# A change to a kernel

A Trainium2 kernel in raw Bass. Each change is traced through the code before it is run; then its result is given, and at the end why.

## The inputs

From the reference program:

~~~python
kernel_name = 'mk_adj_resnorm_d2_adj_r2_c0c3eb'
_drawn_inputs = setup_inputs
def setup_inputs(seed: int=0):
    np.random.seed(seed)
    _w = jnp.asarray
    def _rec_inputs():
        import jax
        import jax.numpy as jnp
        _gk = jax.random.key(seed)
        x = -8.776e-05 + 1 * jax.random.normal(jax.random.fold_in(_gk, 1), (4096, 128), jnp.float32)
        _a = jax.random.bernoulli(jax.random.fold_in(_gk, 2), 0.000976562, (4096, 4096))
        _a = jnp.logical_or(_a, jnp.eye(4096, dtype=bool))
        _af = _a.astype(jnp.float32)
        _af = _af * jax.random.uniform(jax.random.fold_in(_gk, 3), (4096, 4096), jnp.float32, 0.05, 1)
        adj = _af
        return (x, adj)
    x, adj = _rec_inputs()
    def _L0_gnn_setup():
        import jax, jax.numpy as jnp
        import numpy as np
        N = 10000
        D = 128
        F = 128
        K = F // 8
        key = jax.random.key(seed)
        k1, k2, k3, k4, k5 = jax.random.split(key, 5)
        h = jax.random.normal(k1, (N, D), dtype=jnp.float32)
        adj = jax.random.uniform(k2, (N, N), dtype=jnp.float32)
        W1 = jax.random.normal(k3, (D, K), dtype=jnp.float32) * 0.05
        W2 = jax.random.normal(k4, (K, D, F), dtype=jnp.float32) * 0.05
        b = jax.random.normal(k5, (K, F), dtype=jnp.float32) * 0.05
        return {'h': h, 'adj': adj, 'W1': W1, 'W2': W2, 'b': b}
    _L0_gnn_all = _L0_gnn_setup()
    _L0_gnn_in = {k: v for k, v in _L0_gnn_all.items() if k in ('W1', 'W2', 'b')}
    del _L0_gnn_all
    def _L1_gnn_setup():
        import jax, jax.numpy as jnp
        import numpy as np
        N = 4096
        D = 128
        CUTOFF = 1.0
        MU = 1.0
        SIGMA = 0.5
        def sensitivity(r, mu, sigma):
            return jnp.exp(-(1.0 / r - 1.0 / mu) ** 2 / (2.0 * sigma * sigma))
        key = jax.random.key(seed)
        k_z, k_d, k_w = jax.random.split(key, 3)
        z = jax.random.normal(k_z, (N, D), dtype=jnp.float32)
        dist_matrix = jax.random.uniform(k_d, (N, N), dtype=jnp.float32) * 2.0 + 0.05
        W = jax.random.normal(k_w, (D, D), dtype=jnp.float32)
        B = jnp.zeros((D,), dtype=jnp.float32)
        return {'z': z, 'dist_matrix': dist_matrix, 'W': W, 'B': B}
    _L1_gnn_all = _L1_gnn_setup()
    _L1_gnn_in = {k: v for k, v in _L1_gnn_all.items() if k in ('W', 'B')}
    del _L1_gnn_all
    return {'x': x, 'adj': adj, 'L0_gnn_W1': _L0_gnn_in['W1'], 'L0_gnn_W2': _L0_gnn_in['W2'], 'L0_gnn_b': _L0_gnn_in['b'], 'L1_gnn_W': _L1_gnn_in['W'], 'L1_gnn_B': _L1_gnn_in['B']}
def setup_inputs(seed=0):
    import zlib
    import numpy as np
    out = dict(_drawn_inputs(seed))
    spreads = {'L1_gnn_B': (0.0, 0.592)}
    factors = {}
    for name, (base, spread) in spreads.items():
        noise = np.random.default_rng([zlib.crc32(name.encode()), seed]).standard_normal(out[name].shape)
        drawn = base * np.exp(spread * noise) if base else spread * noise
        out[name] = jnp.asarray(drawn.astype(out[name].dtype))
    for name, factor in factors.items():
        out[name] = (out[name] * factor).astype(out[name].dtype)
    return out
~~~

## The kernel

This version passes the check below.

~~~python
from contextlib import ExitStack
import concourse.bass as bass
from concourse import mybir
F32 = mybir.dt.float32
F32R = mybir.dt.float32r
ALU = mybir.AluOpType
ACT = mybir.ActivationFunctionType
P = 128
CH = 4
BW = CH * P
EPS = 1e-5
TINY = 2.0 ** -60
ROW_RING = 4
WT_RING = 8
LATE_SLOTS = 2
L1_BANKS = 4
HW_BANKS = (4, 2)
COL_LAG = 12
SPLIT = (1, 3, 5, 7)
SPLIT_FIRST = (3, 5, 7)
SPLIT_LEAD = 2
DVE_SQUARED = (1, 3, 5, 6, 7)
FIRST_EVEN = 6
LAST_EVEN = 58
LAST_STEPS = (66, 67, 69, 70, 72, 73)
def at_least(engine, semaphore, count):
    if count > 0:
        engine.wait_ge(semaphore, count)
def block_of(tensor, index):
    return tensor[:, bass.ds(index * BW, BW)]
def flat(tile):
    return tile.rearrange("p c n -> p (c n)")
def gnn_kernel(nc, adjT, xT, W1, W1T, W2, b0, W, B, outT):
    NB = adjT.shape[0]
    K = W1.shape[1]
    D = xT.shape[0]
    N = NB * BW
    KG = CH
    QUARTERS = K // KG
    HALF = CH // 2
    GROUPS = HALF * QUARTERS
    STEPS = HALF * K
    FOLDS = HALF * (K.bit_length() - 1)
    TILES = NB * NB
    assert D == P and xT.shape[1] == N and HALF == 2 and NB == WT_RING
    def exp_step(m):
        if m < FIRST_EVEN:
            return 2 * m
        return m + COL_LAG - 5 if m < LAST_EVEN else LAST_STEPS[m - LAST_EVEN]
    def is_split(i):
        return i % NB in (SPLIT if i >= NB else SPLIT_FIRST)
    def on_dve(m):
        if m < FIRST_EVEN or m >= LAST_EVEN:
            return m >= LAST_EVEN
        return m % NB in DVE_SQUARED
    split_tiles = [i for i in range(TILES) if is_split(i)]
    dve_tiles = [m for m in range(TILES) if on_dve(m)]
    act_tiles = [m for m in range(TILES) if not on_dve(m)]
    STEP_COUNT = TILES + COL_LAG + 1
    masks_at = {}
    exps_at = {}
    for m in range(TILES):
        masks_at.setdefault(exp_step(m) - 1, []).append(m)
        exps_at.setdefault(exp_step(m), []).append(m)
    with ExitStack() as ctx:
        def sb(name, shape, dt=F32, stack=ctx):
            return stack.enter_context(nc.sbuf_tensor(name, shape, dt))
        def psum(name, shape, stack=ctx):
            return stack.enter_context(nc.psum_tensor(name, shape, F32))
        def sem(name):
            return ctx.enter_context(nc.semaphore(name))
        x0 = sb("x0", [P, NB * CH, P])
        if SPLIT:
            x0_hi = sb("x0_hi", [P, len(SPLIT) * CH, P], F32R)
            x0_lo = sb("x0_lo", [P, len(SPLIT) * CH, P], F32R)
        sumT = sb("sumT", [P, N])
        row_in = [sb(f"row_in_{s}", [P, CH, BW]) for s in range(ROW_RING)]
        wt = [sb(f"wt_{s}", [P, CH, BW]) for s in range(WT_RING - LATE_SLOTS)]
        x_row = sb("x_row", [P, 2, BW])
        W_sb = sb("W_sb", [P, P])
        W1_sb = sb("W1_sb", [P, K])
        W1T_sb = sb("W1T_sb", [K, P])
        b0_sb = sb("b0_sb", [K, P])
        W1b = sb("W1b", [P, P])
        B_sb = sb("B_sb", [P, CH, P])
        mean_w = sb("mean_w", [P, P])
        centre_w = sb("centre_w", [P, P])
        with ExitStack() as first:
            W2_in = sb("W2_in", [P, K, P], F32, first)
            W2_hi = sb("W2_hi", [P, K, P], F32R, first)
            W2_lo = sb("W2_lo", [P, K, P], F32R, first)
            x_in = sb("x_in", [P, 2, BW], F32, first)
            x_hi = sb("x_hi", [P, 2, BW], F32R, first)
            x_lo = sb("x_lo", [P, 2, BW], F32R, first)
            prods = sb("prods", [P, HALF, K, P], F32, first)
            node = sb("node", [P, 2, CH, K], F32, first)
            part_acc = sb("part_acc", [P, HALF, P], F32, first)
        if SPLIT:
            adj_hi = [sb(f"adj_hi_{s}", [P, CH, BW], F32R) for s in range(2)]
            adj_lo = [sb(f"adj_lo_{s}", [P, CH, BW], F32R) for s in range(2)]
        wt += [sb(f"wt_{s}", [P, CH, BW]) for s in range(WT_RING - LATE_SLOTS, WT_RING)]
        y = sb("y", [P, BW])
        sq = sb("sq", [P, 2, BW])
        rstd = sb("rstd", [P, 2, BW])
        x1T = y
        msg = sb("msg", [P, 2, CH, P])
        acc_ps = psum("acc_ps", [P, 2, BW])
        node_ps = [acc_ps[:, s, 0:CH * K] for s in range(2)]
        with ExitStack() as first:
            hw_ps = [psum(f"hw_ps_{half}", [P, banks, KG, P], first) for half, banks in enumerate(HW_BANKS)]
        l1_ps = psum("l1_ps", [P, L1_BANKS, BW])
        yc_ps = psum("yc_ps", [P, BW])
        var_ps = psum("var_ps", [P, BW])
        w1b_ps = var_ps[:, 0:P]
        msg_ps = var_ps.rearrange("p (c f) -> p c f", f=P)
        yc2_ps = [acc_ps[:, j % 2, :] if j < NB - 2 else l1_ps[:, j % 2, :] for j in range(NB)]
        var2_ps = [yc_ps, var_ps]
        const_in = sem("const_in")
        w1_in = sem("w1_in")
        w2_in = [sem(f"w2_in_{q}") for q in range(QUARTERS)]
        x_in_sem = [sem(f"x_in_{s}") for s in range(2)]
        x_row_in = [sem(f"x_row_in_{s}") for s in range(2)]
        row_tile_in = [sem(f"row_tile_in_{s}") for s in range(ROW_RING)]
        wt_in = [sem(f"wt_in_{s}") for s in range(WT_RING)]
        mean_w_filled = sem("mean_w_filled")
        centre_w_filled = sem("centre_w_filled")
        w1b_made = sem("w1b_made")
        w1b_copied = sem("w1b_copied")
        w2_hi_made = sem("w2_hi_made")
        w2_lo_made = sem("w2_lo_made")
        x_hi_made = sem("x_hi_made")
        x_lo_made = sem("x_lo_made")
        node_made = sem("node_made")
        node_copied = sem("node_copied")
        hw_made = [sem(f"hw_made_{h}") for h in range(2)]
        prods_made = sem("prods_made")
        fold_step = sem("fold_step")
        sum_step = sem("sum_step")
        x0_hi_made = sem("x0_hi_made")
        x0_lo_made = sem("x0_lo_made")
        adj_hi_made = sem("adj_hi_made")
        adj_lo_made = sem("adj_lo_made")
        row_tile_done = sem("row_tile_done")
        acc_done = sem("acc_done")
        y_made = sem("y_made")
        yc_made = sem("yc_made")
        sq_made = sem("sq_made")
        var_made = sem("var_made")
        ln_var_made = sem("ln_var_made")
        rstd_made = sem("rstd_made")
        x1_made = sem("x1_made")
        x1_added = sem("x1_added")
        msg_made = sem("msg_made")
        msg_copied = sem("msg_copied")
        mask_made = sem("mask_made")
        ln_made = sem("ln_made")
        inv_made = sem("inv_made")
        dve_square_made = sem("dve_square_made")
        act_square_made = sem("act_square_made")
        wts_made = sem("wts_made")
        col_tile_done = sem("col_tile_done")
        sum_added = sem("sum_added")
        yc2_made = sem("yc2_made")
        sq2_made = sem("sq2_made")
        var2_made = sem("var2_made")
        ln_var2_made = sem("ln_var2_made")
        rstd2_made = sem("rstd2_made")
        out_made = sem("out_made")
        out_stored = sem("out_stored")
        CONSTS = 4 * 16
        block = ctx.enter_context(nc.Block())
        def load_W2(queue, q):
            ks = slice(q * KG, (q + 1) * KG)
            queue.dma_start(W2_in[:, ks, :], W2[:, ks, :]).then_inc(w2_in[q], 16)
        @block.sync
        def _(sp):
            def load_row_tile(i):
                before = i - ROW_RING
                if before >= 0 and is_split(before):
                    sp.wait_ge(adj_lo_made, split_tiles.index(before) + 1)
                elif before >= 0:
                    sp.wait_ge(row_tile_done, before + 1)
                sp.dma_start(row_in[i % ROW_RING][:, :, :], adjT[i // NB, i % NB]).then_inc(row_tile_in[i % ROW_RING], 16)
            def load_wt(t):
                at_least(sp, col_tile_done, t - WT_RING + 1)
                sp.dma_start(wt[t % WT_RING][:, :, :], adjT[t % NB, t // NB]).then_inc(wt_in[t % WT_RING], 16)
            def load_x_row(r):
                at_least(sp, y_made, r - 1)
                sp.dma_start(x_row[:, r % 2, :], block_of(xT, r)).then_inc(x_row_in[r % 2], 16)
            def load_x(g):
                at_least(sp, x_lo_made, g - 1)
                at_least(sp, node_made, g - 1)
                sp.dma_start(x_in[:, g % 2, :], block_of(xT, g)).then_inc(x_in_sem[g % 2], 16)
            load_x(0)
            for q in range(1, QUARTERS):
                load_W2(sp, q)
            load_x(1)
            sp.dma_start(W1T_sb[:, :], W1T).then_inc(const_in, 16)
            sp.dma_start(b0_sb[:, :], b0).then_inc(const_in, 16)
            sp.dma_start(W_sb[:, :], W).then_inc(const_in, 16)
            sp.dma_start(B_sb[:, :, :], B).then_inc(const_in, 16)
            load_x_row(0)
            for g in (2, 3):
                load_x(g)
            for i in range(ROW_RING):
                load_row_tile(i)
            for t in range(WT_RING - LATE_SLOTS):
                load_wt(t)
            for g in range(4, NB):
                load_x(g)
            sp.wait_ge(sum_step, NB * STEPS)
            sp.wait_ge(fold_step, NB * FOLDS)
            for t in range(WT_RING - LATE_SLOTS, WT_RING):
                load_wt(t)
            for i in range(TILES + COL_LAG):
                if i % NB == 1 and i // NB + 1 < NB:
                    load_x_row(i // NB + 1)
                if i + ROW_RING < TILES:
                    load_row_tile(i + ROW_RING)
                t = i - COL_LAG
                if t >= 0 and t + WT_RING < TILES:
                    load_wt(t + WT_RING)
            for j in range(NB):
                sp.wait_ge(out_made, j + 1)
                sp.dma_start(block_of(outT, j), block_of(sumT, j)).then_inc(out_stored, 16)
            sp.wait_ge(out_stored, 16 * NB)
        @block.tensor
        def _(pe):
            def node_product(g):
                s = g % 2
                pe.wait_ge(x_in_sem[s], 16 * (g // 2 + 1))
                at_least(pe, node_copied, g - 1)
                for c in range(CH):
                    mm = pe.matmul(node_ps[s][:, c * K:(c + 1) * K], x_in[:, s, c * P:(c + 1) * P], W1_sb[:, :],
                                   start=True, stop=True)
                mm.then_inc(node_made, 1)
            def hidden(g):
                s = g % 2
                pe.wait_ge(x_lo_made, g + 1)
                for n in range(GROUPS):
                    for half in range(2):
                        banks = HW_BANKS[half]
                        if half == 0:
                            c, q = n % 2, n // 2
                            at_least(pe, sum_step, g * STEPS + (n - banks) // 2 * 2 * KG + 2 * KG)
                        else:
                            c, q = HALF + n // QUARTERS, n % QUARTERS
                            at_least(pe, prods_made, g * GROUPS + n + 1 - banks)
                        if g == 0:
                            pe.wait_ge(w2_lo_made, q + 1)
                        out = hw_ps[half][:, n % banks, :, :]
                        nodes = slice(c * P, (c + 1) * P)
                        ks = slice(q * KG, (q + 1) * KG)
                        pe.matmul(out, x_hi[:, s, nodes], W2_hi[:, ks, :], start=True, stop=False)
                        pe.matmul(out, x_hi[:, s, nodes], W2_lo[:, ks, :], start=False, stop=False)
                        pe.matmul(out, x_lo[:, s, nodes], W2_hi[:, ks, :], start=False,
                                  stop=True).then_inc(hw_made[half], 1)
                    if n == GROUPS // 2 - 1 and g + 1 < NB:
                        node_product(g + 1)
            def row_tile(i):
                r, g = i // NB, i % NB
                acc = acc_ps[:, r % 2, :]
                if g == 0:
                    at_least(pe, y_made, r - 1)
                if is_split(i):
                    n = split_tiles.index(i)
                    pe.wait_ge(x0_lo_made, SPLIT.index(g) + 1)
                    pe.wait_ge(adj_lo_made, n + 1)
                    hi, lo = adj_hi[n % 2], adj_lo[n % 2]
                    for c in range(CH):
                        k = SPLIT.index(g) * CH + c
                        pe.matmul(acc, x0_hi[:, k, :], hi[:, c, :], start=(g == 0 and c == 0), stop=False)
                        pe.matmul(acc, x0_hi[:, k, :], lo[:, c, :], start=False, stop=False)
                        mm = pe.matmul(acc, x0_lo[:, k, :], hi[:, c, :], start=False, stop=False)
                else:
                    if r == 0:
                        pe.wait_ge(sum_step, (g + 1) * STEPS)
                        pe.wait_ge(fold_step, (g + 1) * FOLDS)
                    pe.wait_ge(row_tile_in[i % ROW_RING], 16 * (i // ROW_RING + 1))
                    for c in range(CH):
                        mm = pe.matmul(acc, x0[:, g * CH + c, :], row_in[i % ROW_RING][:, c, :],
                                       start=(g == 0 and c == 0), stop=False)
                mm.then_inc(row_tile_done, 1)
            def node_bias(r):
                pe.wait_ge(x_row_in[r % 2], 16 * (r // 2 + 1))
                if r == 0:
                    pe.wait_ge(w1b_copied, 1)
                pe.matmul(acc_ps[:, r % 2, :], W1b[:, :], x_row[:, r % 2, :], start=False, stop=True).then_inc(acc_done, 1)
            def centre(r):
                pe.wait_ge(y_made, r + 1)
                if r == 0:
                    pe.wait_ge(centre_w_filled, 2)
                pe.matmul(yc_ps[:, :], centre_w[:, :], y[:, :], start=True, stop=True).then_inc(yc_made, 1)
            def variance(r):
                pe.wait_ge(sq_made, r + 1)
                at_least(pe, msg_copied, r)
                pe.matmul(var_ps[:, :], mean_w[:, :], sq[:, 0, :], start=True, stop=True).then_inc(var_made, 1)
            def messages(r):
                pe.wait_ge(x1_made, r + 1)
                pe.wait_ge(ln_var_made, r + 1)
                for c in range(CH):
                    mm = pe.matmul(msg_ps[:, c, :], x1T[:, c * P:(c + 1) * P], W_sb[:, :], start=True, stop=True)
                mm.then_inc(msg_made, 1)
            def col_tile(t):
                c, j = t // NB, t % NB
                if j == 0:
                    pe.wait_ge(msg_copied, c + 1)
                at_least(pe, sum_added, t - L1_BANKS + 1)
                pe.wait_ge(wts_made, t + 1)
                for k in range(CH):
                    mm = pe.matmul(l1_ps[:, t % L1_BANKS, :], msg[:, c % 2, k, :], wt[t % WT_RING][:, k, :],
                                   start=(k == 0), stop=(k == CH - 1))
                mm.then_inc(col_tile_done, 1)
            def centre2(j):
                pe.wait_ge(sum_added, TILES - NB + j + 1)
                if j < NB - 2:
                    at_least(pe, out_made, j - 1)
                pe.matmul(yc2_ps[j], centre_w[:, :], block_of(sumT, j), start=True,
                          stop=True).then_inc(yc2_made, 1)
            def variance2(j):
                pe.wait_ge(sq2_made, j + 1)
                at_least(pe, ln_var2_made, j - 1)
                pe.matmul(var2_ps[j % 2][:, :], mean_w[:, :], sq[:, j % 2, :], start=True,
                          stop=True).then_inc(var2_made, 1)
            pe.wait_ge(w1_in, 16)
            node_product(0)
            for g in range(NB):
                hidden(g)
            pe.wait_ge(const_in, CONSTS)
            pe.wait_ge(sum_step, NB * STEPS)
            pe.wait_ge(prods_made, NB * GROUPS)
            pe.matmul(w1b_ps, W1T_sb[:, :], b0_sb[:, :], start=True, stop=True).then_inc(w1b_made, 1)
            pe.wait_ge(mean_w_filled, 1)
            for i in range(STEP_COUNT + 2):
                r, g = i // NB, i % NB
                if i < TILES:
                    row_tile(i)
                    if g == NB - 1:
                        node_bias(r)
                if g == 0 and 1 <= r <= NB:
                    centre(r - 1)
                if g == 3 and 1 <= r <= NB:
                    messages(r - 1)
                t = i - COL_LAG
                if 0 <= t < TILES:
                    col_tile(t)
                if g == 1 and 1 <= r <= NB:
                    variance(r - 1)
                j = t - (TILES - NB)
                if 0 <= j - 1 < NB:
                    centre2(j - 1)
                if 0 <= j - 2 < NB:
                    variance2(j - 2)
        @block.scalar
        def _(act):
            def copy_node(g):
                s = g % 2
                act.wait_ge(node_made, g + 1)
                at_least(act, sum_step, (g - 1) * STEPS)
                at_least(act, prods_made, (g - 1) * GROUPS)
                act.activation(node[:, s, :, :], node_ps[s].rearrange("p (c k) -> p c k", k=K),
                               ACT.Copy).then_inc(node_copied, 1)
            def round_x(g):
                s = g % 2
                act.wait_ge(x_in_sem[s], 16 * (g // 2 + 1))
                for half in range(2):
                    at_least(act, hw_made[half], (g - 1) * GROUPS)
                act.activation(x_hi[:, s, :], x_in[:, s, :], ACT.Copy).then_inc(x_hi_made, 1)
            def round_x0(g):
                n = SPLIT.index(g)
                act.wait_ge(sum_step, (g + 1) * STEPS)
                act.wait_ge(fold_step, (g + 1) * FOLDS)
                act.activation(x0_hi[:, n * CH:(n + 1) * CH, :], x0[:, g * CH:(g + 1) * CH, :],
                               ACT.Copy).then_inc(x0_hi_made, 1)
            def first_stage(g):
                s = g % 2
                act.wait_ge(node_copied, g + 1)
                for n in range(GROUPS):
                    c2, q = n // QUARTERS, n % QUARTERS
                    act.wait_ge(hw_made[1], g * GROUPS + n + 1)
                    if q == 0:
                        at_least(act, fold_step, (g - 1) * FOLDS + (c2 + 1) * FOLDS // HALF)
                    for kk in range(KG):
                        k = q * KG + kk
                        op = act.activation(prods[:, c2, k, :], hw_ps[1][:, n % HW_BANKS[1], kk, :], ACT.Copy,
                                            scale=node[:, s, HALF + c2, k:k + 1])
                    op.then_inc(prods_made, 1)
                    if n == 0 and g + 1 < NB:
                        round_x(g + 1)
                    if n == GROUPS - 3 and g + 1 < NB:
                        copy_node(g + 1)
                    if n == GROUPS - 2 and g - 1 in SPLIT:
                        round_x0(g - 1)
            def take_ln(t):
                w = wt[t % WT_RING]
                act.wait_ge(mask_made, t + 1)
                act.activation(w[:, :, :], w[:, :, :], ACT.Ln, bias=TINY).then_inc(ln_made, 1)
            def take_inverse(t):
                w = wt[t % WT_RING]
                act.wait_ge(ln_made, t + 1)
                act.activation(w[:, :, :], w[:, :, :], ACT.Exp, scale=-1.0).then_inc(inv_made, 1)
            def take_square(t):
                w = wt[t % WT_RING]
                act.wait_ge(inv_made, t + 1)
                act.activation(w[:, :, :], w[:, :, :], ACT.Square, bias=-1.0).then_inc(act_square_made, 1)
            def take_exp(t):
                w = wt[t % WT_RING]
                if on_dve(t):
                    act.wait_ge(dve_square_made, dve_tiles.index(t) + 1)
                    act.activation(w[:, :, :], w[:, :, :], ACT.Exp, bias=-2.0, scale=-2.0).then_inc(wts_made, 1)
                else:
                    act.wait_ge(act_square_made, act_tiles.index(t) + 1)
                    act.activation(w[:, :, :], w[:, :, :], ACT.Exp, scale=-2.0).then_inc(wts_made, 1)
            def square(r):
                act.wait_ge(yc_made, r + 1)
                at_least(act, var_made, r)
                act.activation(sq[:, 0, :], yc_ps[:, :], ACT.Square).then_inc(sq_made, 1)
            def inverse_root(r):
                act.wait_ge(var_made, r + 1)
                at_least(act, x1_made, r)
                act.activation(rstd[:, 0, :], var_ps[:, :], ACT.Ln, bias=EPS).then_inc(ln_var_made, 1)
                act.wait_ge(ln_var_made, r + 1)
                act.activation(rstd[:, 0, :], rstd[:, 0, :], ACT.Exp, scale=-0.5).then_inc(rstd_made, 1)
            def square2(j):
                act.wait_ge(yc2_made, j + 1)
                at_least(act, var2_made, j - 1)
                act.activation(sq[:, j % 2, :], yc2_ps[j], ACT.Square).then_inc(sq2_made, 1)
            def inverse_root2(j):
                act.wait_ge(var2_made, j + 1)
                at_least(act, out_made, j - 1)
                act.activation(rstd[:, j % 2, :], var2_ps[j % 2][:, :], ACT.Ln, bias=EPS).then_inc(ln_var2_made, 1)
                act.wait_ge(ln_var2_made, j + 1)
                act.activation(rstd[:, j % 2, :], rstd[:, j % 2, :], ACT.Exp, scale=-0.5).then_inc(rstd2_made, 1)
            load_W2(act, 0)
            act.dma_start(W1_sb[:, :], W1).then_inc(w1_in, 16)
            act.preload_act_table_set("natural_log_exp_and_others")
            round_x(0)
            copy_node(0)
            for g in range(NB):
                first_stage(g)
            left = []
            for i in range(STEP_COUNT + 2):
                r, g = i // NB, i % NB
                if g == 1 and 1 <= r <= NB:
                    square(r - 1)
                if g == 2 and 1 <= r <= NB:
                    inverse_root(r - 1)
                for t in exps_at.get(i, []):
                    take_ln(t)
                    take_inverse(t)
                if i == 0 and NB - 1 in SPLIT:
                    round_x0(NB - 1)
                for t in left:
                    take_exp(t)
                left = []
                for t in exps_at.get(i, []):
                    if on_dve(t):
                        left.append(t)
                    else:
                        take_square(t)
                        take_exp(t)
                j = i - COL_LAG - (TILES - NB)
                if 0 <= j - 1 < NB:
                    square2(j - 1)
                if 0 <= j - 2 < NB:
                    inverse_root2(j - 2)
        @block.vector
        def _(dve):
            def first_remainder_of_x():
                dve.wait_ge(x_hi_made, 1)
                dve.tensor_tensor(x_lo[:, 0, :], x_in[:, 0, :], x_hi[:, 0, :], ALU.subtract).then_inc(x_lo_made, 1)
            def sum_over_k(g):
                s = g % 2
                dve.wait_ge(node_copied, g + 1)
                for q in range(QUARTERS):
                    dve.wait_ge(hw_made[0], g * GROUPS + 2 * q + 2)
                    for kk in range(KG):
                        for c in range(HALF):
                            k = q * KG + kk
                            acc = part_acc[:, c, :]
                            hw = hw_ps[0][:, (2 * q + c) % HW_BANKS[0], kk, :]
                            scale = node[:, s, c, k:k + 1]
                            at_least(dve, sum_step, g * STEPS + 2 * k + c - 1)
                            if k == 0:
                                dve.tensor_scalar(acc, hw, scale, None, ALU.mult).then_inc(sum_step, 1)
                            else:
                                out = x0[:, g * CH + c, :] if k == K - 1 else acc
                                dve.scalar_tensor_tensor(out=out, in0=hw, scalar=scale, in1=acc, op0=ALU.mult,
                                                         op1=ALU.add).then_inc(sum_step, 1)
            def remainder_of_x0(g):
                n = SPLIT.index(g)
                mine = slice(n * CH, (n + 1) * CH)
                whole = slice(g * CH, (g + 1) * CH)
                dve.wait_ge(x0_hi_made, n + 1)
                dve.tensor_tensor(x0_lo[:, mine, :], x0[:, whole, :], x0_hi[:, mine, :],
                                  ALU.subtract).then_inc(x0_lo_made, 1)
            def split_row_tile(i):
                n = split_tiles.index(i)
                hi, lo = adj_hi[n % 2], adj_lo[n % 2]
                whole = row_in[i % ROW_RING]
                dve.wait_ge(row_tile_in[i % ROW_RING], 16 * (i // ROW_RING + 1))
                if n >= 2:
                    dve.wait_ge(row_tile_done, split_tiles[n - 2] + 1)
                dve.tensor_copy(flat(hi[:, :, :]), flat(whole[:, :, :])).then_inc(adj_hi_made, 1)
                dve.wait_ge(adj_hi_made, n + 1)
                dve.tensor_tensor(flat(lo[:, :, :]), flat(whole[:, :, :]), flat(hi[:, :, :]),
                                  ALU.subtract).then_inc(adj_lo_made, 1)
            def mask(t):
                w = flat(wt[t % WT_RING][:, :, :])
                dve.wait_ge(wt_in[t % WT_RING], 16 * (t // WT_RING + 1))
                dve.scalar_tensor_tensor(out=w, in0=w, scalar=1.0, in1=w, op0=ALU.is_lt,
                                         op1=ALU.mult).then_inc(mask_made, 1)
            def take_square(t):
                w = flat(wt[t % WT_RING][:, :, :])
                dve.wait_ge(inv_made, t + 1)
                dve.scalar_tensor_tensor(out=w, in0=w, scalar=2.0, in1=w, op0=ALU.subtract,
                                         op1=ALU.mult).then_inc(dve_square_made, 1)
            def residual(r):
                dve.wait_ge(acc_done, r + 1)
                at_least(dve, msg_made, r)
                at_least(dve, x1_added, r)
                dve.scalar_tensor_tensor(out=y[:, :], in0=acc_ps[:, r % 2, :], scalar=0.0, in1=x_row[:, r % 2, :],
                                         op0=ALU.max, op1=ALU.add).then_inc(y_made, 1)
            def scale_row(r):
                dve.wait_ge(rstd_made, r + 1)
                dve.wait_ge(yc_made, r + 1)
                dve.tensor_tensor(x1T[:, :], yc_ps[:, :], rstd[:, 0, :], ALU.mult).then_inc(x1_made, 1)
            def add_row(r):
                dve.wait_ge(x1_made, r + 1)
                if r == 0:
                    dve.tensor_copy(block_of(sumT, r), x1T[:, :]).then_inc(x1_added, 1)
                    return
                dve.wait_ge(sum_added, last_part(r) + 1)
                dve.tensor_tensor(block_of(sumT, r), block_of(sumT, r), x1T[:, :], ALU.add).then_inc(x1_added, 1)
            def last_part(r):
                return max(t for t in range(r, TILES, NB) if t + COL_LAG + 1 <= NB * (r + 1) + 2)
            def copy_messages(r):
                dve.wait_ge(msg_made, r + 1)
                at_least(dve, col_tile_done, (r - 1) * NB)
                dve.tensor_tensor(msg[:, r % 2, :, :], msg_ps[:, :, :], B_sb[:, :, :], ALU.add).then_inc(msg_copied, 1)
            def add_part(t):
                j = t % NB
                dve.wait_ge(col_tile_done, t + 1)
                if t == j and j > 0:
                    dve.tensor_copy(block_of(sumT, j), l1_ps[:, t % L1_BANKS, :]).then_inc(sum_added, 1)
                    return
                at_least(dve, sum_added, t - NB + 1)
                if NB * (j + 1) + 2 < t + COL_LAG + 1:
                    dve.wait_ge(x1_added, j + 1)
                dve.tensor_tensor(block_of(sumT, j), l1_ps[:, t % L1_BANKS, :], block_of(sumT, j),
                                  ALU.add).then_inc(sum_added, 1)
            def split_W2(q):
                ks = slice(q * KG, (q + 1) * KG)
                dve.wait_ge(w2_in[q], 16)
                dve.tensor_copy(W2_hi[:, ks, :], W2_in[:, ks, :]).then_inc(w2_hi_made, 1)
                dve.wait_ge(w2_hi_made, q + 1)
                dve.tensor_tensor(W2_lo[:, ks, :], W2_in[:, ks, :], W2_hi[:, ks, :],
                                  ALU.subtract).then_inc(w2_lo_made, 1)
            def finish(j):
                dve.wait_ge(rstd2_made, j + 1)
                dve.tensor_tensor(block_of(sumT, j), yc2_ps[j], rstd[:, j % 2, :],
                                  ALU.mult).then_inc(out_made, 1)
            split_W2(0)
            first_remainder_of_x()
            for q in range(1, QUARTERS):
                split_W2(q)
            for g in range(NB):
                sum_over_k(g)
            for half in range(2):
                dve.wait_ge(hw_made[half], NB * GROUPS)
            mask(0)
            dve.wait_ge(w1b_made, 1)
            dve.tensor_copy(W1b[:, :], w1b_ps).then_inc(w1b_copied, 1)
            remainders = [g for g in SPLIT]
            for i in range(STEP_COUNT + 4):
                r, g = i // NB, i % NB
                if g == 0 and 1 <= r <= NB:
                    residual(r - 1)
                if g == 4 and 1 <= r <= NB:
                    copy_messages(r - 1)
                if 0 <= i - COL_LAG - 1 < TILES:
                    add_part(i - COL_LAG - 1)
                if i + SPLIT_LEAD < TILES and is_split(i + SPLIT_LEAD):
                    while remainders and remainders[0] <= (i + SPLIT_LEAD if i + SPLIT_LEAD < NB else NB):
                        remainder_of_x0(remainders.pop(0))
                    split_row_tile(i + SPLIT_LEAD)
                for t in masks_at.get(i, []):
                    mask(t)
                if g == 2 and 1 <= r <= NB:
                    scale_row(r - 1)
                    add_row(r - 1)
                for t in exps_at.get(i - 1, []):
                    if on_dve(t):
                        take_square(t)
                j = i - COL_LAG - (TILES - NB) - 3
                if 0 <= j < NB:
                    finish(j)
        @block.gpsimd
        def _(pool):
            def fold(g):
                step = g * FOLDS
                for c2 in range(HALF):
                    pool.wait_ge(prods_made, g * GROUPS + (c2 + 1) * QUARTERS)
                    left = K // 2
                    while left:
                        out = x0[:, bass.ds(g * CH + HALF + c2, 1), :] if left == 1 else prods[:, c2, 0:left, :]
                        if left < K // 2:
                            pool.wait_ge(fold_step, step)
                        pool.tensor_tensor(out, prods[:, c2, 0:left, :], prods[:, c2, left:2 * left, :],
                                           ALU.add).then_inc(fold_step, 1)
                        step = step + 1
                        left //= 2
            def remainder_of_x(g):
                s = g % 2
                pool.wait_ge(x_hi_made, g + 1)
                pool.tensor_tensor(x_lo[:, s, :], x_in[:, s, :], x_hi[:, s, :], ALU.subtract).then_inc(x_lo_made, 1)
            pool.memset(mean_w[:, :], 1.0 / D).then_inc(mean_w_filled, 1)
            pool.memset(centre_w[:, :], -1.0 / D).then_inc(centre_w_filled, 1)
            pool.wait_ge(centre_w_filled, 1)
            pool.affine_select(out=centre_w[:, :], in_=centre_w[:, :], pattern=[[-1, P]], compare_op=ALU.not_equal,
                               fill=1.0 - 1.0 / D, base=0, channel_multiplier=1).then_inc(centre_w_filled, 1)
            for g in range(NB):
                if g + 1 < NB:
                    remainder_of_x(g + 1)
                fold(g)
def kernel(x, adj, L0_gnn_W1, L0_gnn_W2, L0_gnn_b, L1_gnn_W, L1_gnn_B):
    import numpy as np
    import concourse.bacc as bacc
    from concourse.bass_utils import run_bass_kernel_spmd
    x, adj, W1, W2, b0, W, B = (np.asarray(a) for a in (x, adj, L0_gnn_W1, L0_gnn_W2, L0_gnn_b, L1_gnn_W, L1_gnn_B))
    n, d = x.shape
    blocks = n // BW
    adjT = adj.reshape(blocks, BW, blocks, CH, P).transpose(0, 2, 4, 3, 1)
    arrays = {
        "adjT": adjT, "xT": x.T, "W1": W1, "W1T": W1.T, "W2": W2.transpose(1, 0, 2), "b0": b0, "W": W,
        "B": np.broadcast_to(B, (P, CH, d)),
    }
    arrays = {f"{name}_dram": np.ascontiguousarray(a) for name, a in arrays.items()}
    nc = bacc.Bacc("TRN2", target_bir_lowering=False, num_devices=1)
    args = [nc.dram_tensor(name, a.shape, mybir.dt.from_np(a.dtype), kind="ExternalInput").ap()
            for name, a in arrays.items()]
    outT = nc.dram_tensor("outT_dram", (d, n), F32, kind="ExternalOutput").ap()
    gnn_kernel(nc, *args, outT)
    result = run_bass_kernel_spmd(nc, [arrays], core_ids=[0])
    return np.ascontiguousarray(result.results[0]["outT_dram"].T)
~~~

## The check

Each version is built for the chip and then run in the instruction-level simulator with its race detector on. The run must end, and the outputs must be finite and agree with the reference within bounds. A version can fail by a data race, a semaphore race, a deadlock, NaN or inf, wrong values, a read of memory that it has not written, or a refusal by the build. The simulator fills memory that was never written with NaN and refuses most reads of bytes that still belong to an earlier tile.

## Change 1, to the kernel above

~~~diff
--- before.py
+++ after.py
@@ -15,14 +15,15 @@
 LATE_SLOTS = 2
 L1_BANKS = 4
 HW_BANKS = (4, 2)
-COL_LAG = 12
+COL_LAG = 13
 SPLIT = (1, 3, 5, 7)
 SPLIT_FIRST = (3, 5, 7)
 SPLIT_LEAD = 2
 DVE_SQUARED = (1, 3, 5, 6, 7)
-FIRST_EVEN = 6
-LAST_EVEN = 58
-LAST_STEPS = (66, 67, 69, 70, 72, 73)
+FIRST_STEPS = (0, 3, 5, 7, 10, 12)
+FIRST_EVEN = len(FIRST_STEPS)
+LAST_STEPS = (67, 68, 69, 71, 72, 73)
+LAST_EVEN = 64 - len(LAST_STEPS)
 def at_least(engine, semaphore, count):
     if count > 0:
         engine.wait_ge(semaphore, count)
@@ -45,7 +46,7 @@
     assert D == P and xT.shape[1] == N and HALF == 2 and NB == WT_RING
     def exp_step(m):
         if m < FIRST_EVEN:
-            return 2 * m
+            return FIRST_STEPS[m]
         return m + COL_LAG - 5 if m < LAST_EVEN else LAST_STEPS[m - LAST_EVEN]
     def is_split(i):
         return i % NB in (SPLIT if i >= NB else SPLIT_FIRST)
@@ -111,10 +112,10 @@
         l1_ps = psum("l1_ps", [P, L1_BANKS, BW])
         yc_ps = psum("yc_ps", [P, BW])
         var_ps = psum("var_ps", [P, BW])
-        w1b_ps = var_ps[:, 0:P]
+        w1b_ps = acc_ps[:, 1, P:2 * P]
         msg_ps = var_ps.rearrange("p (c f) -> p c f", f=P)
-        yc2_ps = [acc_ps[:, j % 2, :] if j < NB - 2 else l1_ps[:, j % 2, :] for j in range(NB)]
-        var2_ps = [yc_ps, var_ps]
+        yc2_ps = [(acc_ps[:, 0, :], acc_ps[:, 1, :], yc_ps[:, :])[j % 3] if j < NB - 2 else l1_ps[:, j % 2, :]
+                  for j in range(NB)]
         const_in = sem("const_in")
         w1_in = sem("w1_in")
         w2_in = [sem(f"w2_in_{q}") for q in range(QUARTERS)]
@@ -208,15 +209,16 @@
                 load_wt(t)
             for g in range(4, NB):
                 load_x(g)
-            sp.wait_ge(sum_step, NB * STEPS)
-            sp.wait_ge(fold_step, NB * FOLDS)
-            for t in range(WT_RING - LATE_SLOTS, WT_RING):
-                load_wt(t)
             for i in range(TILES + COL_LAG):
                 if i % NB == 1 and i // NB + 1 < NB:
                     load_x_row(i // NB + 1)
                 if i + ROW_RING < TILES:
                     load_row_tile(i + ROW_RING)
+                if i == 3:
+                    sp.wait_ge(sum_step, NB * STEPS)
+                    sp.wait_ge(fold_step, NB * FOLDS)
+                if 3 <= i < 3 + LATE_SLOTS:
+                    load_wt(WT_RING - LATE_SLOTS + i - 3)
                 t = i - COL_LAG
                 if t >= 0 and t + WT_RING < TILES:
                     load_wt(t + WT_RING)
@@ -257,6 +259,9 @@
                                   stop=True).then_inc(hw_made[half], 1)
                     if n == GROUPS // 2 - 1 and g + 1 < NB:
                         node_product(g + 1)
+                    if n == GROUPS // 2 and g == 1:
+                        pe.wait_ge(const_in, CONSTS)
+                        pe.matmul(w1b_ps, W1T_sb[:, :], b0_sb[:, :], start=True, stop=True).then_inc(w1b_made, 1)
             def row_tile(i):
                 r, g = i // NB, i % NB
                 acc = acc_ps[:, r % 2, :]
@@ -314,22 +319,18 @@
             def centre2(j):
                 pe.wait_ge(sum_added, TILES - NB + j + 1)
                 if j < NB - 2:
-                    at_least(pe, out_made, j - 1)
+                    at_least(pe, out_made, j - 2)
                 pe.matmul(yc2_ps[j], centre_w[:, :], block_of(sumT, j), start=True,
                           stop=True).then_inc(yc2_made, 1)
             def variance2(j):
                 pe.wait_ge(sq2_made, j + 1)
-                at_least(pe, ln_var2_made, j - 1)
-                pe.matmul(var2_ps[j % 2][:, :], mean_w[:, :], sq[:, j % 2, :], start=True,
+                at_least(pe, ln_var2_made, j)
+                pe.matmul(var_ps[:, :], mean_w[:, :], sq[:, j % 2, :], start=True,
                           stop=True).then_inc(var2_made, 1)
             pe.wait_ge(w1_in, 16)
             node_product(0)
             for g in range(NB):
                 hidden(g)
-            pe.wait_ge(const_in, CONSTS)
-            pe.wait_ge(sum_step, NB * STEPS)
-            pe.wait_ge(prods_made, NB * GROUPS)
-            pe.matmul(w1b_ps, W1T_sb[:, :], b0_sb[:, :], start=True, stop=True).then_inc(w1b_made, 1)
             pe.wait_ge(mean_w_filled, 1)
             for i in range(STEP_COUNT + 2):
                 r, g = i // NB, i % NB
@@ -339,7 +340,7 @@
                         node_bias(r)
                 if g == 0 and 1 <= r <= NB:
                     centre(r - 1)
-                if g == 3 and 1 <= r <= NB:
+                if g == 4 and 1 <= r <= NB:
                     messages(r - 1)
                 t = i - COL_LAG
                 if 0 <= t < TILES:
@@ -428,7 +429,7 @@
             def inverse_root2(j):
                 act.wait_ge(var2_made, j + 1)
                 at_least(act, out_made, j - 1)
-                act.activation(rstd[:, j % 2, :], var2_ps[j % 2][:, :], ACT.Ln, bias=EPS).then_inc(ln_var2_made, 1)
+                act.activation(rstd[:, j % 2, :], var_ps[:, :], ACT.Ln, bias=EPS).then_inc(ln_var2_made, 1)
                 act.wait_ge(ln_var2_made, j + 1)
                 act.activation(rstd[:, j % 2, :], rstd[:, j % 2, :], ACT.Exp, scale=-0.5).then_inc(rstd2_made, 1)
             load_W2(act, 0)
@@ -533,7 +534,7 @@
                 dve.wait_ge(sum_added, last_part(r) + 1)
                 dve.tensor_tensor(block_of(sumT, r), block_of(sumT, r), x1T[:, :], ALU.add).then_inc(x1_added, 1)
             def last_part(r):
-                return max(t for t in range(r, TILES, NB) if t + COL_LAG + 1 <= NB * (r + 1) + 2)
+                return max(t for t in range(r, TILES, NB) if t + COL_LAG + 1 <= NB * (r + 1) + 3)
             def copy_messages(r):
                 dve.wait_ge(msg_made, r + 1)
                 at_least(dve, col_tile_done, (r - 1) * NB)
@@ -545,7 +546,7 @@
                     dve.tensor_copy(block_of(sumT, j), l1_ps[:, t % L1_BANKS, :]).then_inc(sum_added, 1)
                     return
                 at_least(dve, sum_added, t - NB + 1)
-                if NB * (j + 1) + 2 < t + COL_LAG + 1:
+                if NB * (j + 1) + 3 < t + COL_LAG + 1:
                     dve.wait_ge(x1_added, j + 1)
                 dve.tensor_tensor(block_of(sumT, j), l1_ps[:, t % L1_BANKS, :], block_of(sumT, j),
                                   ALU.add).then_inc(sum_added, 1)
@@ -566,32 +567,34 @@
                 split_W2(q)
             for g in range(NB):
                 sum_over_k(g)
+                if g == 1:
+                    dve.wait_ge(w1b_made, 1)
+                    dve.tensor_copy(W1b[:, :], w1b_ps).then_inc(w1b_copied, 1)
             for half in range(2):
                 dve.wait_ge(hw_made[half], NB * GROUPS)
             mask(0)
-            dve.wait_ge(w1b_made, 1)
-            dve.tensor_copy(W1b[:, :], w1b_ps).then_inc(w1b_copied, 1)
             remainders = [g for g in SPLIT]
             for i in range(STEP_COUNT + 4):
                 r, g = i // NB, i % NB
                 if g == 0 and 1 <= r <= NB:
                     residual(r - 1)
-                if g == 4 and 1 <= r <= NB:
+                if g == 5 and 1 <= r <= NB:
                     copy_messages(r - 1)
+                if g == 3 and 1 <= r <= NB:
+                    scale_row(r - 1)
                 if 0 <= i - COL_LAG - 1 < TILES:
                     add_part(i - COL_LAG - 1)
+                if g == 3 and 1 <= r <= NB:
+                    add_row(r - 1)
+                for t in exps_at.get(i - 1, []):
+                    if on_dve(t):
+                        take_square(t)
+                for t in masks_at.get(i, []):
+                    mask(t)
                 if i + SPLIT_LEAD < TILES and is_split(i + SPLIT_LEAD):
                     while remainders and remainders[0] <= (i + SPLIT_LEAD if i + SPLIT_LEAD < NB else NB):
                         remainder_of_x0(remainders.pop(0))
                     split_row_tile(i + SPLIT_LEAD)
-                for t in masks_at.get(i, []):
-                    mask(t)
-                if g == 2 and 1 <= r <= NB:
-                    scale_row(r - 1)
-                    add_row(r - 1)
-                for t in exps_at.get(i - 1, []):
-                    if on_dve(t):
-                        take_square(t)
                 j = i - COL_LAG - (TILES - NB) - 3
                 if 0 <= j < NB:
                     finish(j)
~~~

### Trace

1. Hunks in order.
- Constants: `COL_LAG` 13; `FIRST_STEPS`, new `LAST_STEPS`; `FIRST_EVEN` 6, `LAST_EVEN` 58. `STEP_COUNT` becomes 78.
- `exp_step` reads `FIRST_STEPS`; the middle rule is m+8.
- `w1b_ps` moves to `acc_ps[:, 1, P:2*P]`; `yc2_ps` rotates acc0, acc1, `yc_ps` for j<6; `var2_ps` is dropped.
- SP: late loads of `wt_6`, `wt_7` move to i=3, 4, with the `sum_step`/`fold_step` waits at i=3.
- PE: the `w1b` matmul moves into `hidden(1)`, n=4.
- `centre2` waits `out_made` j-2; `variance2` waits `ln_var2_made` j and writes `var_ps`.
- PE: the block after the `hidden` loop goes, with waits on `const_in`, `sum_step` 256, `prods_made` 64.
- `messages` moves to g=4; `inverse_root2` reads `var_ps`.
- `last_part` and `add_part` bounds go to +3.
- DVE: the `W1b` copy follows `sum_over_k(1)`; the step body is reordered, with `scale_row`/`add_row` at g=3 and `copy_messages` at g=5.

2. Sizes: NB=8, K=16, GROUPS=8, STEPS=32, FOLDS=8, TILES=64. `acc_ps` is [128, 2, 512] fp32, one 2 KiB bank per slot. `node_ps[1]` is columns 0:64 of slot 1 and `w1b_ps` is columns 128:256 of it: the same bank, all 128 partitions, disjoint bytes. The matmul has K=16 partitions and output [128,128], which is legal. No space grows.

3. The PE write of `w1b_ps` against earlier users of slot 1. `copy_node(1)` on ACT reads `node_ps[1]` and increments `node_copied` to 2. PE in `hidden(1)`, n=4, half 0 waits `sum_step` ≥ 32+0+8=40, so DVE is inside `sum_over_k(1)`, which began with `dve.wait_ge(node_copied, g + 1)` = 2. The ACT read is complete before the write. `const_in` 64: SP issues the four constants after `load_x(1)` with no wait on PE, so no cycle arises here.

4. The DVE read of `w1b_ps` against later users of slot 1. The read is `dve.tensor_copy(W1b[:, :], w1b_ps)`, after `sum_over_k(1)` and `w1b_made` ≥ 1, incrementing only `w1b_copied`. The next PE write to that bank is `node_product(3)`, issued in `hidden(2)` after n=3. Its own waits are `x_in_sem[1]` ≥ 32 and `node_copied` ≥ 2, neither tied to `w1b_copied`. The `hidden(2)` waits before it, `sum_step` ≥ 64+(n-4)//2*8+8:
- n=0: 56
- n=1: 56
- n=2: 64
- n=3: 64

Count 64 is the last instruction of `sum_over_k(1)`, which precedes the copy in the DVE stream. Does anything else put the copy first? The half 1 waits are `prods_made` ≥ 16+n+1-2, 18 at n=3. That is ACT in `first_stage(2)`, which waits on `node_copied` 3, `hw_made[1]` and `fold_step`, none of them from DVE after the copy. `x_lo_made` ≥ 3 comes from Pool. SP's `load_x(3)` waits `x_lo_made` 2 and `node_made` 2. So `node_product(3)` and the copy are released by the same event and are unordered.

The Trainium skill, PSUM — Partial Sum Buffer, states that a TensorE write and a VectorE read in one bank and quadrant collide even on disjoint columns, and that guarding goes by bank. `pe.wait_ge(w1b_copied, 1)` exists only in `node_bias(0)`, far later. This is a bank conflict that nothing orders. The data stored in PSUM survives, since `start=True` clears bits, not data, and columns 0:64 are disjoint from 128:256.

5. ACT's `copy_node(3)` reads the same bank at n=5 of `first_stage(2)`, after `hw_made[1]` ≥ 22. PE's n=4, half 0 waited `sum_step` ≥ 72, which DVE reaches only through instructions queued after the copy. On the FIFO DVE queue this read falls behind the copy. The exposed pair remains the one in step 4.

6. Removed PE waits, `sum_step` 256 and `prods_made` 64. `row_tile(0)` writes acc slot 0, whose last reader is `copy_node(6)`. `hidden(7)` waited `sum_step` up to 224+8+8=240, which implies `node_copied` ≥ 8, so both node copies are complete. `yc_ps`, `var_ps` and `l1_ps` alias `hw_ps`. `centre(0)` at i=8 follows `row_tile(7)`, a split tile waiting `x0_lo_made` 4. That needs `round_x0(7)`, which waits `sum_step` 256 and `fold_step` 64, the latter implying `prods_made` 64. These waits are covered transitively. `W_sb` in `messages` and `B_sb` stay behind `const_in` through step 3.

7. SP late loads. At i=0..2 SP loads row tiles 4, 5, 6 after `row_tile_done` 1, 2, 3. At i=3 `load_row_tile(7)` waits `adj_lo_made` 1, then the two waits, then `load_wt(6)`; `load_wt(7)` comes at i=4. `mask(6)` is at step 13 and `mask(7)` at step 14, later than anything SP needs before them. `masks_at`: m=1 at 2, m=2 at 4, m=5 at 11, m=6 at 13, m=57 at 64, m=58 at 66, in increasing order. `load_wt(8)` is at SP i=13 after `col_tile_done` 1 (PE step 13), and `mask(8)` is at DVE step 15. For m=63, the mask is at 72 and needs `col_tile` 55 at step 68. No cycle shows.

8. Row chain for r=0. DVE `residual` at 8, PE `centre` at 8, ACT `square` at 9, PE `variance` at 9, ACT `inverse_root` at 10, DVE `scale_row` at 11, PE `messages` at 12, DVE `copy_messages` at 13, PE `col_tile(0)` at 13. `add_row(0)` at 11 copies into block 0, and `add_part(0)` at 14 tests 11<14 and waits `x1_added` 1. For j=1, `add_part(1)` is at 15. `add_row(1)` at 19 has `last_part` with t+14≤19, so t=1 and `sum_added` 2. At j=5, step 51, `add_part(37)` is issued just before `add_row(5)`; 51<51 is false and `last_part(5)`=37, which agrees with the new order. `exp_step(t)`=t+8 precedes `col_tile` at t+13.

9. Tail. `centre2(j)` is at PE step 70+j, `variance2(j)` at 71+j, `finish(j)` at DVE step 72+j. `centre2(2)` writes `yc_ps`, last read by `scale_row(7)` at DVE step 67; it waits `sum_added` 59 from step 72, later on the DVE queue. `centre2(3)` reuses acc0 after `out_made` ≥ 1, which is `finish(0)`; j=5 waits 3, which is `finish(2)`. For j=6, 7, `l1_ps` banks 0 and 1 were last read by `add_part(60)` and `add_part(61)`, covered by `sum_added` 63 and 64. `variance2(j)` waits `ln_var2_made` j, the previous reader of `var_ps`. For j=0, `msg_ps` was read by `copy_messages(7)` at step 69, and `col_tile(56)` waited `msg_copied` 8. Loop ranges 80 and 82 reach j=7 at steps 78 and 79. The tail closes.

10. Weighing. No deadlock, build refusal or unwritten read appears in steps 6 to 9. The fault met first is in step 4: the DVE copy from `w1b_ps` and PE's `node_product(3)` touch slot 1 of `acc_ps` with no ordering edge, early in the first stage. The bytes are disjoint, so a detector that goes only by address would let it pass with correct values. One that goes by bank should report it. The forecast is a data race of the PSUM bank conflict kind.

Verdict before the run: it fails with a data race (chance of passing: 30 in 100).

### Result

The version failed with a data race.

~~~text
PsumBankConflict: PSUM bank conflict (core 0): PE WRITE(acc_ps) and the earlier DVE READ(acc_ps) both use PSUM bank 1, partitions 0-31, and nothing orders them: the earlier instruction is DVE instruction #74 and engine PE is only synchronized with DVE instructions through #73.
Prior Instruction I-3216 : DVE TensorCopy wait:S[w1b_made]>=1 out=[dt.float32@W1b_set:[[128, 128], [1, 128]]] in=[dt.float32@acc_ps_set+640:[[1024, 128], [1, 128]]]  update:S[w1b_copied]++1
Current Instruction I-552 :  PE Matmult wait:S[node_copied]>=2 out=[dt.float32@acc_ps_set+512:[[1024, 128], [1, 16]]] in=[dt.float32@W1_sb_set:[[16, 128], [1, 16]], dt.float32@x_in_set+512:[[1024, 128], [1, 128]]] start_tensor_calc=True stop_tensor_calc=True tile_size=(128, 128) tile_position=(0, 0) 
  F
~~~

## Trying a fix

Step 4 found this fault: the message's DVE instruction #74 is its `W1b` copy at `acc_ps` offset 640, and the PE write at 512 is its `node_product(3)`, both in PSUM bank 1. PE must wait for `w1b_copied` before that write.

~~~diff
--- before.py
+++ after.py
@@ -233,4 +233,6 @@
                 pe.wait_ge(x_in_sem[s], 16 * (g // 2 + 1))
                 at_least(pe, node_copied, g - 1)
+                if g == 3:
+                    pe.wait_ge(w1b_copied, 1)
                 for c in range(CH):
                     mm = pe.matmul(node_ps[s][:, c * K:(c + 1) * K], x_in[:, s, c * P:(c + 1) * P], W1_sb[:, :],
~~~

The next PE write to bank 1 now follows the DVE read, and `copy_node(3)` follows through `node_made`. The copy needs only `hidden(1)`, already issued, so the wait closes no cycle; `w1b_copied` counts one. No space is added. The remaining risk is a later fault hidden by the early stop, in the moved row steps or the tail, yet their waits hold when recounted, so a pass is likely. Chance of passing: 87 in 100.

The patched version passed the check.

The passing run confirms that PE's wait orders the two accesses and that nothing the check sees was hidden behind them; the patched version was not run on a chip. The patch cures the fault and gives up only the overlap of `node_product(3)` with the copy. "The copy needs only `hidden(1)`" is too narrow: `sum_over_k(1)` also waits on ACT's `node_copied`. The same wait in `node_bias(0)` is now redundant.

## Why change 1 failed

The deciding rule comes from the Trainium skill, PSUM — Partial Sum Buffer: two engines in one bank and quadrant collide even on disjoint columns. In the original kernel the same copy read `var_ps[:, 0:P]` after the whole first stage, and the next TensorE write there, `variance(0)`, came after the `w1b_copied` wait in `node_bias(0)`. A run on a chip would be harmed when the two overlap: that page reports error 1004 and mostly wrong data for the colliding reader, here `W1b` (not run).

The trace in hindsight. Step 4 decided it, with the right pair and cause; its counts 56, 56, 64, 64 recompute. Step 6's count also holds: at n=6 and 7 `hidden(7)` waits `sum_step` ≥ 224+8+8=240. The result settles the doubt in step 10: for two engines in PSUM the detector goes by bank and quadrant, not by address. The patched version leaves the code of steps 6 to 9 alone, so the passing run found no second fault there. In the failing version step 5's ordering runs through later VectorE instructions rather than a wait on `w1b_copied`; in the patched version `copy_node(3)` waits for `node_product(3)`, which now follows that wait, so the passing run does not test step 5's argument.

To carry over. When a small PSUM result is moved into spare columns of a bank that another tensor still uses, list every other access to that bank in the same quadrants, ScalarE and VectorE reads included, and check that waits order it against the new write and the new read wherever the engines differ. A later access by another engine than the reader's must come, through a wait earlier in its own queue or a chain of other engines' waits, after a count reached at or after the new reader's instruction, not the one just before it.
